# A change to a kernel

A Trainium2 kernel in raw Bass. Each change is traced through the code before it is run; then its result is given, and at the end why.

## The inputs

The reference program's inputs, by name, type and shape:

~~~text
x: float32 [6250, 128]
src: int32 [206250]
dst: int32 [206250]
edge_type_3: int32 [206250]
node_type_3: int32 [6250]
L0_gnn_W: float32 [128, 128]
L0_gnn_b: float32 [128]
L0_gnn_gamma: float32 [128]
L0_gnn_beta: float32 [128]
L1_gnn_W_e: float32 [3, 128, 128]
L1_gnn_b_e: float32 [3, 128]
L1_gnn_W_n: float32 [3, 128, 512]
L1_gnn_b_n: float32 [3, 128]
L2_gnn_eps: float32 [1]
L2_gnn_W1: float32 [128, 128]
L2_gnn_b1: float32 [128]
L2_gnn_g1: float32 [128]
L2_gnn_beta1: float32 [128]
L2_gnn_W2: float32 [128, 128]
L2_gnn_b2: float32 [128]
L2_gnn_g2: float32 [128]
L2_gnn_beta2: float32 [128]
L3_gnn_fc_w: float32 [128, 128]
L3_gnn_fc_b: float32 [128]
L3_gnn_f_lw: float32 [128, 128]
L3_gnn_f_lb: float32 [128]
L3_gnn_f_rw: float32 [128, 128]
L3_gnn_n_lw: float32 [128, 128]
L3_gnn_n_lb: float32 [128]
L3_gnn_n_rw: float32 [128, 128]
~~~

## The kernel

This version passes the check below. Parts that the changes do not touch are left out, as marked.

~~~python
import concourse.bass as bass
from concourse import mybir
from contextlib import ExitStack
class Chain:
    def __init__(self, eng, sem):
        self.eng, self.sem, self.done, self.turn = eng, sem, 0, 0
    def link(self, ins):
        ins.then_inc(self.sem, 1)
        self.done += 1
        self.eng.wait_ge(self.sem, self.turn + self.done)
    def enter(self, i, per_turn):
        self.before, self.per, self.turn = self.done, per_turn, i * per_turn
    def leave(self, turns):
        assert self.done - self.before == self.per, (self.done - self.before, self.per)
        self.done, self.turn = self.before + turns * self.per, 0
def gnn_resnorm_kernel(nc, x, edges, dst, node_type, mats, cols, rows, eps2, out):
    fp32, bf16, fp16 = mybir.dt.float32, mybir.dt.bfloat16, mybir.dt.float16
    fp8, u8, i16, i32 = mybir.dt.float8e4, mybir.dt.uint8, mybir.dt.int16, mybir.dt.int32
    ALU, ACT, AX = mybir.AluOpType, mybir.ActivationFunctionType, mybir.AxisListType
    N, D = x.shape
    E = edges.shape[0]
    T = 3
    P = 128
    NT = -(-N // P)
    NP = NT * P
    LASTN = N - (NT - 1) * P
    GT = 4
    NG = -(-NT // GT)
    WN = 2
    WE = 128
    SBW = P // WN
    NH = -(-NT // 2)
    KINDS = T + 1
    AC = KINDS * NT
    BW = 16
    NB = SBW // BW
    UW = 4
    UPB = SBW // UW
    FIELD = 256.0
    BYTE = 2.0 ** -9
    HEADS = 375
    HROW = E // HEADS
    ROWS_AT_ONCE = 5
    assert HEADS * HROW == E and NT % 2 == 1
    CI = 7
    NC = NT // CI
    PARTS = 2
    BN_EPS = LN_EPS = 1e-5
    XMAX = 11.5
    X_SCALE = 2.0 ** 11
    MAXCOUNT = 16.0
    EARLY = ["W"] + [f"We{t}" for t in range(T)] + [f"Wn{k}{t}" for k in range(T + 1) for t in range(T)]
    LATE = ["W1", "W2", "fc", "f_lw", "f_rw", "n_lw", "n_rw"]
    MAT = {n: i for i, n in enumerate(EARLY)} | {n: i for i, n in enumerate(LATE)}
    COL = {n: i for i, n in enumerate(
        ["b", "gamma", "beta", "b1", "g1", "beta1", "b2", "g2", "beta2", "f_lb", "n_lb", "fc_b"])}
    ALL = T
    PASSES = [ALL, 0, 1, 2, ALL, ALL, ALL]
    NPASS = len(PASSES)
    CH = 125
    NCH = E // CH
    assert NCH * CH == E
    table = nc.dram_tensor("table", (NP, PARTS, D), fp16, kind="Internal").ap()
    sums = nc.dram_tensor("sums", (NP, D), fp32, kind="Internal").ap()
    adj = nc.dram_tensor("adjacency", (KINDS, NT, P, NT * P), u8, kind="Internal").ap()
    ctx = ExitStack()
    with ctx:
        def sb(name, shape, dt):
            return ctx.enter_context(nc.sbuf_tensor(name, shape, dt))
        def sem(name):
            return ctx.enter_context(nc.semaphore(name))
        x_nm = sb("x_nm", [P, NT, D], fp32)
        feat = sb("feat", [P, 2, NP], fp32)
        xT, hT = feat[:, 0, :], feat[:, 1, :]
        stage = [feat[:, s, :].bitcast(fp8).rearrange("p (k i d) -> p k i d", k=KINDS, d=P) for s in range(2)]
        deg_row = sb("deg_row", [P, NP], fp32)
        z = sb("z", [P, NT, D], fp32)
        z_row = z[:, :, :].rearrange("p i d -> p (i d)")
        work = sb("work", [P, 10000], fp32)
        parts = work[:, 0:PARTS * NT * D // 2].bitcast(fp16).rearrange("p (s i d) -> p s i d", s=PARTS, d=D)
        scale = sb("scale", [P, T + 2, 2], fp32)
        bound = sb("bound", [P, 8], fp32)
        ring = sb("ring", [P, NC, GT, CI * P], u8)
        wts = sb("wts", [P, len(EARLY), D], fp32)
        cvec = sb("cvec", [P, len(COL)], fp32)
        rvec = sb("rvec", [1, 2, T * D], fp32)
        eps_c = sb("eps_c", [P, 1], fp32)
        ident = sb("ident", [P, P], fp32)
        ones = sb("ones", [P, P], fp32)
        ones_h = sb("ones_h", [P, P], fp16)
# ... lines 91 to 108 left out
        def of_ring(words):
            o[0] += words
            assert o[0] <= ring_f.shape[1]
            return ring_f[:, o[0] - words:o[0]]
# ... lines 113 to 120 left out
        c_dst, c_typ, c_dup, c_idf = (of_ring(1)[0:CH] for _ in range(4))
        zeros = of_ring(GT * P)
        sums_n = of_ring(GT * P).rearrange("p (i d) -> p i d", d=D)
        at = [0]
        def scratch(words):
            at[0] += words
            assert at[0] <= work.shape[1]
            return work[:, at[0] - words:at[0]]
        onehot = scratch(BW * (AC + P)).bitcast(fp16).rearrange("p (s n) -> p s n", s=2)
        OH_T, OH_A, OH_L = T * NT * BW, AC * BW, (AC + P) * BW
        keysT = scratch(4 * P // 2).bitcast(fp16).rearrange("p (a w) -> p a w", a=4)
        key_d = scratch(P)
        g3 = scratch(3 * WE).bitcast(i32)
        deg_acc, deg_max, deg_hi, deg_b = (scratch(NT) for _ in range(4))
        deg_i = scratch(NT).bitcast(i32)
        bnd = scratch(NH)
        cnt, cnt2, row_f = (scratch(NH) for _ in range(3))
        bnd_i, row_i = scratch(NH).bitcast(i32), scratch(NH).bitcast(i32)
        g3v = g3.rearrange("p (e a) -> p a e", a=3)
        lo_i, hi_i, dl, ge0, valid, key = (scratch(WE) for _ in range(6))
        kw = scratch(3 * WE).rearrange("p (a e) -> p a e", a=3)
        iota_r = scratch(AC * BW // 2).bitcast(fp16)
        bias_b = work[:, PARTS * NT * D // 2:PARTS * NT * D // 2 + 2 * T * D].rearrange("p (a d) -> p a d", a=2)
        square = work[:, PARTS * NT * D // 2 + 2 * T * D:PARTS * NT * D // 2 + 3 * T * D]
        f_flat = feat[:, :, :].rearrange("p a n -> p (a n)")
        iota_i = f_flat[:, 0:AC * BW].bitcast(i32)
        NR = 8
# ... lines 148 to 154 left out
        ps = ctx.enter_context(nc.psum_tensor("ps", [P, 8, 512], fp32))
        A_BANK, DEG_BANK, MISC = (0, 2, 4), 6, 7
        AGG, PROJ, SRC, XT, TR = (0, 1), 2, (2, 3), (4, 5), (6, 7)
        made = {}
        def S(signal, phase=""):
            name = f"{signal}{phase}"
            if name not in made:
                made[name] = ctx.enter_context(nc.semaphore(name))
            return made[name]
        block = ctx.enter_context(nc.Block())
        def gw(g):
            return min(GT * P, NP - g * GT * P)
        def cols_of(g):
            return slice(g * GT * P, g * GT * P + gw(g))
        def tiles_of(g):
            return range(GT * g, min(GT * (g + 1), NT))
        def banks_of(u):
            return A_BANK[u % 3 if u < UPB - 1 else 1]
        def bank(i, w=512):
            return ps[:, i, 0:w]
        def nodes(buf, g):
            return buf[:, GT * g:min(GT * (g + 1), NT), :].rearrange("p i d -> p (i d)")
        def in_turns(eng, one, then=None):
            one(0, 0, GT * P)
            one(1, 1, GT * P)
            if then:
                then()
            with eng.Fori(0, (NG - 3) // 2) as k:
                one(2 * k + 2, 0, GT * P)
                one(2 * k + 3, 1, GT * P)
            one(NG - 1, 0, gw(NG - 1))
        def hold(eng, signal, value):
            eng.wait_ge(signal, value)
            if not isinstance(value, int):
                eng.sem_inc(S("holds"), 1)
        def scale_of(p):
            k = {0: 0, 1: 1, 2: 2, 3: 3, 6: T + 1}.get(p)
            return (X_SCALE, 1.0 / (X_SCALE * BYTE)) if k is None else (scale[:, k, 0:1], scale[:, k, 1:2])
        def table_init(sp, n, ready, count):
            sp.wait_ge(ready, count)
            sp.wait_ge(S("zeros_ready"), 1)
            for k in range(PARTS):
                sp.dma_start(table[:, k, :].rearrange("(i p) d -> p i d", p=P), parts[:, k]).then_inc(S("init_done"), 16)
            for g in range(NG):
                sp.dma_start(sums[g * GT * P:g * GT * P + gw(g), :].rearrange("(i p) d -> p i d", p=P),
                             zeros[:, 0:gw(g)].rearrange("p (i d) -> p i d", d=D)).then_inc(S("init_done"), 16)
            sp.wait_ge(S("init_done"), 16 * (PARTS + NG) * (n + 1))
        def any_edges_sync(sp, n):
            sp.dma_start(c_edges, edges[0:CH, :]).then_inc(S("chunk_edges_in", n // 2), 16)
            with sp.Fori(1, NCH) as i:
                hold(sp, S("sums_put", n // 2), 16 * i + 16 * (n % 2 * NCH))
                sp.dma_start(c_edges, edges[bass.ds(i * CH, CH), :]).then_inc(S("chunk_edges_in", n // 2), 16)
            sp.wait_ge(S("sums_put", n // 2), 16 * (n % 2 + 1) * NCH)
        def any_edges_pool(pool, n, src, dst_col):
# ... lines 209 to 220 left out
        def any_edges_vector(dve, ch, n, kind, dst_col):
            with dve.Fori(0, NCH) as i:
# ... lines 223 to 239 left out
                ch.link(dve.tensor_tensor(c_new, c_old, bank(PROJ + 1)[0:CH, 0:D], ALU.add))
                dve.tensor_tensor(c_new, c_new, bank(PROJ + 1)[0:CH, D:2 * D], ALU.add).then_inc(S("chunk_new"), 1)
                dve.wait_ge(S("chunk_new"), i + (n * NCH + 1))
                ch.leave(NCH)
        def any_edges_tensor(pe, n):
            with pe.Fori(0, NCH) as i:
                pe.wait_ge(S("chunk_diag"), i + (n * NCH + 1))
                pe.matmul(bank(PROJ, CH)[0:CH], ones[0:CH, 0:CH], c_diag, start=True, stop=True).then_inc(S("chunk_spread"), 1)
                pe.wait_ge(S("chunk_sel"), i + (n * NCH + 1))
                pe.wait_ge(S("chunk_rows_in", n // 2), 16 * i + 16 * (n % 2 * NCH + 1))
                pe.matmul(bank(PROJ + 1)[0:CH, 0:PARTS * D], c_sel, c_rows, start=True, stop=True).then_inc(S("chunk_sum"), 1)
        def read_flag(eng):
            eng.wait_ge(S("flag_ready"), 1)
            return eng.value_load(flag[0:1, 0:1], min_val=0, max_val=1)
        def wait_sums(eng, p, g):
            eng.wait_ge(S("chunk_used"), NC * (NG * p + g + 1))
        @block.sync
        def _(sp):
# ... lines 258 to 269 left out
            def store(s, block_i):
                hold(sp, S("evacuated"), (block_i + 1) * UPB)
                sp.dma_start(adj[:, bass.ds(block_i, 1), :, :].rearrange("k o p n -> p (k o) n"),
                             stage[s].rearrange("p k i d -> p k (i d)").bitcast(u8)).then_inc(S("stored", s), 16)
            store(0, 0)
            with sp.Fori(0, NH - 1) as k:
                store(1, 2 * k + 1)
                store(0, 2 * k + 2)
            sp.wait_ge(S("stored", 0), 16 * NH)
            sp.wait_ge(S("stored", 1), 16 * NH)
            any_edges = read_flag(sp)
            with sp.If(any_edges > 0):
# ... lines 282 to 295 left out
            def load_sums(p, g, width, first):
                if not first:
                    hold(sp, S("chunk_used"), NC * (NG * p + g))
                sp.dma_start(sums_n[:, 0:width, :], sums[bass.ds(g * (GT * P), width * P), :]
                             .rearrange("(i p) d -> p i d", p=P)).then_inc(S("sums_in"), 16)
            def load(p, g, width, first=False):
                if isinstance(g, int) and g == 0:
                    with sp.If(any_edges > 0):
                        table_init(sp, 2 + p, S("parts_ready"), NG * (p + 1))
                        any_edges_sync(sp, 2 + p)
                    sp.nop()
                with sp.If(any_edges > 0):
                    load_sums(p, g, width, first)
                with sp.Else():
                    load_chunks(p, g, width, first)
                sp.nop()
            def load_chunks(p, g, width, first):
                for c in range(NC):
                    if not first:
                        hold(sp, S("chunk_used"), NC * (NG * p + g - 1) + c + 1)
                    sp.dma_start(ring[:, c, 0:width, :],
                                 adj[PASSES[p], bass.ds(GT * g, width), :, c * CI * P:(c + 1) * CI * P]
                                 .rearrange("b p n -> p b n")).then_inc(S("chunk_in", c), 16)
# ... lines 319 to 336 left out
        def _(pool):
            consts = S("consts")
            pool.memset(x_nm[:, NT - 1, :], 0.0).then_inc(consts, 1)
            pool.memset(nt_i[:, NT - 1:NT], 0).then_inc(consts, 1)
            pool.iota(bnd_i[:, :], pattern=[[P * WN, NH]], base=0, channel_multiplier=WN).then_inc(consts, 1)
            pool.memset(ones[:, :], 1.0).then_inc(consts, 1)
            pool.iota(iota_i, pattern=[[1, AC], [0, BW]], base=1, channel_multiplier=0).then_inc(consts, 1)
            pool.iota(probe_i[:, 0, :], pattern=[[1, int(MAXCOUNT)]], base=1, channel_multiplier=0).then_inc(consts, 1)
            pool.memset(ones_h[:, :], 1.0).then_inc(consts, 1)
            pool.memset(ident[:, :], 0.0).then_inc(consts, 1)
            pool.wait_ge(consts, 8)
# ... lines 348 to 371 left out
                for p in range(NPASS):
                    any_edges_pool(pool, 2 + p, 0, 1)
            pool.nop()
        @block.scalar
        def _(act):
            act.sem_inc(S("stored", 1), 16)
            def evacuate(s, block_i, u):
                hold(act, S("counts_ready"), block_i * UPB + u + 1)
                act.activation(
                    stage[s].rearrange("p k i d -> p (k i) d").bitcast(i16)[:, :, u * UW:(u + 1) * UW].rearrange("p c (b w) -> p b w c", w=2),
                    ps[:, banks_of(u):banks_of(u) + UW // 2, 0:2 * AC].rearrange("p b (w c) -> p b w c", w=2),
                    ACT.Copy).then_inc(S("evacuated"), 1)
            def copy_degree(block_i):
                act.wait_ge(S("degree_ready"), block_i + 1)
                act.activation(deg_row[:, bass.ds(block_i * P, P)], bank(MISC)[:, 3 * P:4 * P],
                               ACT.Copy, scale=1.0 / BYTE).then_inc(S("degree_copied"), 1)
            def block_of(s, block_i, stored_before):
                if stored_before is not None:
                    act.wait_ge(S("stored", s), stored_before)
                for u in range(UPB):
                    evacuate(s, block_i, u)
                    if u == 5 and stored_before is not None:
                        copy_degree(block_i - 1)
            block_of(0, 0, None)
            with act.Fori(0, NH - 1) as k:
                block_of(1, 2 * k + 1, 16 * k + 16)
                block_of(0, 2 * k + 2, 16 * k + 16)
            copy_degree(NT - 1)
            act.wait_ge(S("degree_inverse"), 1)
            act.activation(deg_out[:, :], deg_out[:, :], ACT.Sqrt).then_inc(S("degree_norm"), 1)
            def split(p, source):
                if p > 0:
                    wait_sums(act, p - 1, NG - 1)
                for j in range(NG):
                    src = source(j)
                    act.activation(nodes(parts[:, 0], j), src, ACT.Copy, scale=scale_of(p)[0]).then_inc(S("hi_ready"), 1)
            def of_tmp(p):
                def source(j):
                    act.wait_ge(S("src_ready", p), j + 1)
                    return tmp[:, j % 2, 0:gw(j)]
                return source
            def of_x(layer):
                def source(j):
                    act.wait_ge(S("x_ready", layer), j + 1)
                    return nodes(x_nm, j)
                return source
            def of_message(p):
                def source(j):
                    m = tmp[:, j % 2, 0:gw(j)]
                    act.wait_ge(S("bias_added"), j + 1 + NG * (p - 1))
                    act.activation(m, m, ACT.Relu).then_inc(S("src_ready", p), 1)
                    act.wait_ge(S("src_ready", p), j + 1)
                    return m
                return source
            def relu_x(g, b, w):
                act.activation(tmp[:, b, 0:w], xT[:, bass.ds(g * (GT * P), w)], ACT.Relu).then_inc(S("self_ready"), 1)
            def of_psum(p, func):
                def source(j):
                    act.wait_ge(S("src_in_psum"), j + 1 + NG * T)
                    if j >= 2:
                        act.wait_ge(S("parts_ready"), j - 1 + NG * p)
                    act.activation(tmp[:, j % 2, 0:gw(j)], bank(SRC[j % 2], gw(j)), func).then_inc(S("src_ready", p), 1)
                    act.wait_ge(S("src_ready", p), j + 1)
                    return tmp[:, j % 2, 0:gw(j)]
                return source
            def copy_aggregates(p, first=None, then=None):
                def one(g, b, w):
                    if not isinstance(g, int) or g > 0:
                        act.wait_ge(S("proj_done"), g + NG * p)
                    if first:
                        first(g, b, w)
                    wait_sums(act, p, g)
                    act.activation(agg_s[:, 0:w], bank(AGG[b], w), ACT.Copy, scale=scale_of(p)[1]).then_inc(S("agg_copied"), 1)
                in_turns(act, one, then)
            def to_feat(p, to, func, bias, unscale=1.0):
                def one(g, b, w):
                    act.wait_ge(S("proj_done"), g + 1 + NG * p)
                    if to is None:
                        if not isinstance(g, int) or g >= 2:
                            act.wait_ge(S("h_in_psum", 3), g - 1)
                        dest = tmp[:, b, 0:w]
                    else:
                        dest = to[:, bass.ds(g * (GT * P), w)]
                    act.activation(dest, bank(PROJ, w), func, bias=bias, scale=unscale).then_inc(S("proj_used"), 1)
                in_turns(act, one)
            def std(v, kind, n, count=1):
                act.wait_ge(S(f"{kind}_var_ready", n), count)
                act.activation(v, v, ACT.Sqrt).then_inc(S(f"{kind}_std_ready", n), 1)
            def bn_std(n):
                std(bn_a[:, 1:2], "bn", n)
            def bn_relu(n):
                bn_std(n)
                act.wait_ge(S("bn_ready"), n + 1)
                for g in range(NG):
                    act.activation(hT[:, cols_of(g)], hT[:, cols_of(g)], ACT.Relu, bias=bn_a[:, 5:6],
                                   scale=bn_a[:, 4:5]).then_inc(S("relu_done"), 1)
            def copy_xT(layer, by_group):
                if not by_group:
                    std(mv[:, :, 1], "ln", layer)
                for s in range(NG + 2):
                    if by_group and s < NG:
                        std(mv[:, GT * s:GT * s + len(tiles_of(s)), 1], "ln", layer, s + 1)
                    if s >= 2:
                        g = s - 2
                        act.wait_ge(S("xT_in_psum"), g + 1 + NG * layer)
                        act.activation(xT[:, cols_of(g)], bank(XT[g % 2], gw(g)), ACT.Copy).then_inc(S("xT_ready"), 1)
            act.wait_ge(S("cols_in"), 16)
            split(0, of_tmp(0))
            def degree_and_norms():
                act.wait_ge(S("degree_inverse"), 2)
                act.activation(z_row, deg_row[:, :], ACT.Sqrt).then_inc(S("degree_norm"), 1)
                act.wait_ge(S("norms_ready"), 1)
                act.activation(bound[:, 1:1 + T], bound[:, 1:1 + T], ACT.Sqrt).then_inc(S("norms_rooted"), 1)
            copy_aggregates(0, then=degree_and_norms)
            bn_relu(0)
# ... lines 487 to 503 left out
            act.wait_ge(S("norms_ready"), 2)
            act.activation(bound[:, 1:3], bound[:, 1:3], ACT.Sqrt).then_inc(S("norms_rooted"), 1)
            split(5, of_x(2))
            to_feat(5, hT, ACT.Relu, cvec[:, COL["f_lb"]:COL["f_lb"] + 1])
# ... lines 508 to 512 left out
        def _(dve):
# ... lines 514 to 519 left out
            def power_of_two(k):
                b, sc, inv = bound[:, 0:1], scale[:, k, 0:1], scale[:, k, 1:2]
                link(dve.tensor_scalar(b, b, 2.0 ** -80, None, op0=ALU.max))
                link(dve.tensor_scalar(inv.bitcast(i32), b.bitcast(i32), 0x7F800000, None, op0=ALU.bitwise_and))
                link(dve.tensor_scalar(sc.bitcast(i32), inv.bitcast(i32), -1.0, float(254 << 23), op0=ALU.mult, op1=ALU.add))
                link(dve.tensor_scalar(sc, sc, 2.0 ** 14, None, op0=ALU.mult))
                link(dve.tensor_scalar(inv, inv, 2.0 ** -14 / BYTE, None, op0=ALU.mult))
# ... lines 527 to 537 left out
            dve.tensor_reduce(bound[:, 1:2], x_nm[:, :, :].rearrange("p i d -> p (i d)"), axis=AX.X, op=ALU.max,
                              apply_absolute_value=True).then_inc(S("xmax_ready"), 1)
            dve.wait_ge(S("xmax_turned"), 1)
            dve.tensor_reduce(bound[0:1, 2:3], bank(0, P)[0:1, :], axis=AX.X, op=ALU.max).then_inc(S("xmax_ready"), 1)
            dve.wait_ge(S("xmax_spread"), 1)
            link(dve.tensor_copy(bound[:, 0:1], bank(1, 1)))
# ... lines 544 to 553 left out
            link(dve.scalar_tensor_tensor(probe_f[:, :], probe_i[:, 0, :], float(P * BYTE), bank(DEG_BANK, int(MAXCOUNT)),
                                          op0=ALU.mult, op1=ALU.not_equal))
            dve.tensor_reduce(bound[:, 7:8], probe_f[:, :], axis=AX.X, op=ALU.max).then_inc(S("probe_done"), 1)
            link(dve.memset(deg_acc[:, :], 0.0))
            link(dve.memset(deg_max[:, :], 0.0))
# ... lines 559 to 568 left out
                link(dve.tensor_tensor(dl, dl, valid, ALU.mult))
                dve.scalar_tensor_tensor(kw[:, 0, :], dl, 2.0 * P, kw[:, 0, :], op0=ALU.mult, op1=ALU.add)
                dve.scalar_tensor_tensor(kw[:, 2, :], hi_i.bitcast(i32), 1.0, valid, op0=ALU.add, op1=ALU.mult)
                dve.scalar_tensor_tensor(kw[:, 1, :], key, 1.0, valid, op0=ALU.add, op1=ALU.mult).then_inc(S("keys_ready"), 1)
            def next_gather(h):
                dve.wait_ge(S("keys_ready"), h)
                dve.tensor_copy(next_i[:, :], start_i[:, bass.ds(h, 1)]).then_inc(S("index_ready"), 1)
            def take_keys(h):
                dve.wait_ge(S("keys_in_psum"), h + 1)
                link(dve.tensor_scalar(key_d, bank(MISC, P), 2.0 * P, None, op0=ALU.is_ge))
                dve.tensor_scalar(keysT[:, 3, :], key_d, FIELD - 1.0, 1.0, op0=ALU.mult, op1=ALU.add)
                dve.scalar_tensor_tensor(keysT[:, 2, :], key_d, -2.0 * P, bank(MISC, P), op0=ALU.mult, op1=ALU.add)
                dve.tensor_copy(keysT[:, 0:2, :], bank(MISC)[:, P:3 * P].rearrange("p (a w) -> p a w", a=2)).then_inc(S("keys_taken"), 1)
                dve.wait_ge(S("keys_taken"), h + 1)
            def onehots(block_i, half, b):
                s = b % 2
                B = NB * block_i + b
                if not (isinstance(B, int) and B < 2):
                    dve.wait_ge(S("onehots_used"), B - 1)
                w = half * SBW + b * BW
                def columns(c0, c1):
                    return onehot[:, s, c0:c1].rearrange("p (c w) -> p c w", w=BW)
                def key(a, c0, c1):
                    return keysT[:, a, w:w + BW].unsqueeze(1).to_broadcast([P, (c1 - c0) // BW, BW])
                for a, c0, c1 in ((2, OH_A, OH_L), (0, 0, OH_T), (1, OH_T, OH_A)):
                    dve.tensor_tensor(columns(c0, c1), iota_r[:, 0:c1 - c0].rearrange("p (c w) -> p c w", w=BW),
                                      key(a, c0, c1), ALU.is_equal).then_inc(S("onehot_steps"), 1)
                dve.wait_ge(S("onehot_steps"), 3 * B + 1)
                ins = dve.tensor_tensor(columns(OH_A, OH_L), columns(OH_A, OH_L), key(3, OH_A, OH_L), ALU.mult)
                ins.then_inc(S("onehots_ready"), 1)
            def take_outdegrees(block_i, step):
                dve.wait_ge(S("onehots_used"), NB * (block_i + 1))
                step(dve.tensor_copy(deg_i, bank(DEG_BANK, NT)))
                step(dve.tensor_scalar(deg_i, deg_i, 8, None, op0=ALU.logical_shift_right))
                step(dve.scalar_tensor_tensor(deg_b, deg_i, 1.0 - FIELD, bank(DEG_BANK, NT), op0=ALU.mult, op1=ALU.add))
                dve.tensor_tensor(deg_acc[:, :], deg_acc[:, :], deg_b, ALU.add)
                dve.tensor_tensor(deg_max[:, :], deg_max[:, :], deg_b, ALU.max).then_inc(S("outdegrees_taken"), 1)
                dve.wait_ge(S("outdegrees_taken"), block_i + 1)
            window_keys(0)
            next_gather(1)
# ... lines 609 to 623 left out
                    if b == 0:
                        take_outdegrees(2 * k + 1, link)
                    if b == 1:
                        next_gather(k + 2)
                ch.leave(NH - 1)
            take_outdegrees(NT - 1, link)
            dve.tensor_copy(deg_out[:, :], deg_acc[:, :])
            dve.tensor_reduce(bound[:, 1:2], deg_acc, axis=AX.X, op=ALU.add)
            link(dve.tensor_reduce(bound[:, 2:3], deg_max, axis=AX.X, op=ALU.max))
            link(dve.tensor_scalar(bound[:, 2:3], bound[:, 2:3], MAXCOUNT, None, op0=ALU.is_gt))
            dve.tensor_tensor(bound[:, 2:3], bound[:, 2:3], bound[:, 7:8], ALU.add).then_inc(S("holds_counted"), 1)
            dve.wait_ge(S("holds_summed"), 1)
            link(dve.tensor_copy(bound[0:1, 4:6], bank(PROJ, 2)[0:1, :]))
            link(dve.tensor_scalar(bound[0:1, 4:5], bound[0:1, 4:5], float(E), None, op0=ALU.not_equal))
            link(dve.tensor_tensor(bound[0:1, 4:5], bound[0:1, 4:5], bound[0:1, 5:6], ALU.add))
            dve.tensor_scalar(flag[0:1, 0:1], bound[0:1, 4:5], 1.0, None, op0=ALU.min).then_inc(S("flag_ready"), 1)
            dve.wait_ge(S("degree_copied"), NT)
            any_edges = read_flag(dve)
            ach = Chain(dve, S("any_steps"))
            with dve.If(any_edges > 0):
                dve.memset(parts[:, 0], 1.0)
                dve.memset(parts[:, 1], 0.0).then_inc(S("ones_ready"), 1)
                dve.wait_ge(S("tri_ready"), 2)
                any_edges_vector(dve, ach, 0, ALL, 1)
                for g in range(NG):
                    dve.wait_ge(S("any_degree_turned"), g + 1)
                    dve.tensor_scalar(deg_row[:, cols_of(g)], bank(AGG[0], gw(g)), 1.0 / BYTE, None, op0=ALU.mult).then_inc(S("any_degree_taken"), 1)
                any_edges_vector(dve, ach, 1, ALL, 0)
                dve.wait_ge(S("any_outdegree_in"), 16)
# ... lines 653 to 658 left out
            for t in range(T):
                link(dve.tensor_scalar(nt_m[:, t, :], nt_i[:, :], float(t), None, op0=ALU.is_equal))
            def subtract(p, source):
                for j in range(NG):
                    src = source(j)
                    dve.wait_ge(S("hi_ready"), j + 1 + NG * p)
                    dve.scalar_tensor_tensor(nodes(parts[:, 1], j), src, scale_of(p)[0], nodes(parts[:, 0], j),
                                             op0=ALU.mult, op1=ALU.subtract).then_inc(S("parts_ready"), 1)
                any_sums(p)
            def of_tmp(p):
                def source(j):
                    dve.wait_ge(S("src_ready", p), j + 1)
                    return tmp[:, j % 2, 0:gw(j)]
                return source
            def scaled(j):
                def scale_x(j):
                    for n, i in enumerate(tiles_of(j)):
                        ins = dve.tensor_scalar(tmp[:, j % 2, n * P:(n + 1) * P], x_nm[:, i, :], deg_out[:, i:i + 1], None, op0=ALU.mult)
                    ins.then_inc(S("src_ready", 0), 1)
# ... lines 678 to 685 left out
            def stats_of(k, g, w):
                n = w if not isinstance(g, int) or g < NG - 1 else N - (NG - 1) * GT * P
                dve.bn_stats(stats[:, bass.ds(g, 1), :].rearrange("p o s -> p (o s)"),
                             hT[:, bass.ds(g * (GT * P), n)]).then_inc(S("stats_done", k), 1)
            def bn_scale(n, gamma, beta):
                dve.wait_ge(S("stats_done", n), NG)
                link(dve.bn_aggr(bn_a[:, 0:2], stats[:, 0:NG, :].rearrange("p g s -> p (g s)")))
                dve.tensor_scalar(bn_a[:, 1:2], bn_a[:, 1:2], BN_EPS, None, op0=ALU.add).then_inc(S("bn_var_ready", n), 1)
                dve.wait_ge(S("bn_std_ready", n), 1)
                link(dve.reciprocal(bn_a[:, 1:2], bn_a[:, 1:2]))
                link(dve.tensor_tensor(bn_a[:, 4:5], bn_a[:, 1:2], cvec[:, COL[gamma]:COL[gamma] + 1], ALU.mult))
                link(dve.tensor_tensor(bn_a[:, 3:4], bn_a[:, 0:1], bn_a[:, 4:5], ALU.mult))
                dve.tensor_tensor(bn_a[:, 5:6], cvec[:, COL[beta]:COL[beta] + 1], bn_a[:, 3:4], ALU.subtract).then_inc(S("bn_ready"), 1)
            def apart():
                dve.sem_inc(S("vector_holds"), 1)
            def tile(buf, i):
                return buf[:, i, :] if isinstance(i, int) else buf[:, bass.ds(i, 1), :].rearrange("p o d -> p (o d)")
            def node_stats(y, to, width):
                for n in range(width // P):
                    ins = dve.bn_stats(stats[:, n, :], y(n))
                link(ins)
                apart()
                for n in range(width // P):
                    ins = dve.bn_aggr(to(n), stats[:, n, :])
                link(ins)
            def normalize(layer, g):
                for i in tiles_of(g):
                    ins = dve.tensor_scalar(x_nm[:, i, :], x_nm[:, i, :], mv[:, i, 0:1], mv[:, i, 1:2],
                                            op0=ALU.subtract, op1=ALU.mult)
                ins.then_inc(S("x_ready", layer), 1)
# ... lines 716 to 739 left out
            def layer_norm(layer):
                dve.tensor_scalar(mv[:, :, 1], mv[:, :, 1], LN_EPS, None, op0=ALU.add).then_inc(S("ln_var_ready", layer), 1)
                dve.wait_ge(S("ln_std_ready", layer), 1)
                link(dve.reciprocal(mv[:, :, 1], mv[:, :, 1]))
                for g in range(NG):
                    normalize(layer, g)
                dve.wait_ge(S("x_ready", layer), NG)
            def plus_transposed(layer, times):
                def y(g):
                    dve.wait_ge(S("h_in_psum", layer), g + 1)
                    dve.scalar_tensor_tensor(nodes(x_nm, g), nodes(x_nm, g), times, bank(TR[g % 2], gw(g)),
                                             op0=ALU.mult, op1=ALU.add).then_inc(S("h_taken", layer), 1)
                return y
            def any_sums(p):
                with dve.If(any_edges > 0):
                    any_edges_vector(dve, ach, 2 + p, PASSES[p], 1)
                dve.nop()
# ... lines 757 to 780 left out
            def layer0_h(g, b, w):
                dve.wait_ge(S("proj_done"), g + 1)
                c = bass.ds(g * (GT * P), w)
                dve.tensor_tensor(hT[:, c], bank(PROJ, w), z_row[:, c], ALU.mult).then_inc(S("proj_used"), 1)
                dve.wait_ge(S("proj_used"), g + 1)
                dve.tensor_scalar(hT[:, c], hT[:, c], cvec[:, 0:1], None, op0=ALU.add).then_inc(S("h_ready", 0), 1)
                dve.wait_ge(S("h_ready", 0), g + 1)
                stats_of(0, g, w)
# ... lines 789 to 806 left out
                def add_bias(j):
                    n = gw(j) // P
                    dve.wait_ge(S("src_in_psum"), j + 1 + NG * t)
                    dve.tensor_tensor(tmp[:, j % 2, 0:gw(j)].rearrange("p (n d) -> p n d", d=D),
                                      bank(SRC[j % 2], gw(j)).rearrange("p (n d) -> p n d", d=D),
                                      bias_b[:, 0, t * D:(t + 1) * D].unsqueeze(1).to_broadcast([P, n, D]),
                                      ALU.add).then_inc(S("bias_added"), 1)
                def source(j):
                    if j == 0:
                        add_bias(0)
                    if j + 1 < NG:
                        if j > 0:
                            dve.wait_ge(S("parts_ready"), NG * (1 + t) + j)
                        add_bias(j + 1)
                    dve.wait_ge(S("src_ready", 1 + t), j + 1)
                    return tmp[:, j % 2, 0:gw(j)]
# ... lines 823 to 848 left out
            def of_x(j):
                return nodes(x_nm, j)
# ... lines 851 to 853 left out
            def plus_self(g, b, w):
                wait_sums(dve, 4, g)
                if not isinstance(g, int) or g > 0:
                    dve.wait_ge(S("proj_done"), g + NG * 4)
                dve.scalar_tensor_tensor(agg_s[:, 0:w], xT[:, bass.ds(g * (GT * P), w)], bn_a[:, 7:8], bank(AGG[b], w),
                                         op0=ALU.mult, op1=ALU.add).then_inc(S("agg_copied"), 1)
            def layer2(g, b, w):
                plus_self(g, b, w)
                if isinstance(g, int) and g == 0:
                    return
                dve.wait_ge(S("proj_used"), g + NG * 4)
                stats_of(1, g - 1, GT * P)
# ... lines 866 to 893 left out
                def mean(g, b, w):
                    wait_sums(dve, p, g)
                    if not isinstance(g, int) or g > 0:
                        dve.wait_ge(S("proj_done"), g + NG * p)
                    dve.scalar_tensor_tensor(agg_s[:, 0:w], bank(AGG[b], w), scale_of(p)[1],
                                             deg_row[:, bass.ds(g * (GT * P), w)],
                                             op0=ALU.mult, op1=ALU.mult).then_inc(S("agg_copied"), 1)
                def result(g, b, w):
                    dve.wait_ge(S("h_in_psum", 3), g + 1)
                    c = slice(GT * g, GT * g + w // P) if isinstance(g, int) else bass.ds(g * GT, w // P)
                    x_g = x_nm[:, c, :].rearrange("p i d -> p (i d)")
                    y = z_row[:, b * GT * P:b * GT * P + w]
                    dve.tensor_tensor(y, x_g, bank(TR[b], w), ALU.add).then_inc(S("h_taken", 3), 1)
                    dve.wait_ge(S("h_taken", 3), g + 3)
                    apart()
                    dve.tensor_copy(x_g, y)
                    node_stats(lambda n: y[:, n * P:(n + 1) * P], lambda n: mv_g[:, n, :], w)
                    link(dve.tensor_copy(mv[:, c, :], mv_g[:, 0:w // P, :]))
# ... lines 912 to 928 left out
        def _(pe):
            def mat(name):
                return wts[:, MAT[name], :]
            pe.wait_ge(S("consts"), 9)
            def transposes(buf, g, to):
                for n, i in enumerate(tiles_of(g)):
                    ins = pe.transpose(to[:, n * P:(n + 1) * P], buf(i), ident[:, :])
                return ins
            pe.wait_ge(S("heads_ready"), 1)
            pe.matmul(bank(MISC, HEADS), ones[0:1, :], head_f, start=True, stop=True).then_inc(S("heads_spread"), 1)
            pe.wait_ge(S("xmax_ready"), 1)
            pe.transpose(bank(0)[0:1, 0:P], bound[:, 1:2], ident[:, :]).then_inc(S("xmax_turned"), 1)
            pe.wait_ge(S("xmax_ready"), 2)
            pe.matmul(bank(1, 1), ones[0:1, :], bound[0:1, 2:3], start=True, stop=True).then_inc(S("xmax_spread"), 1)
            def turn_keys(h):
                pe.wait_ge(S("keys_ready"), h + 1)
                for a in range(3):
                    ins = pe.transpose(bank(MISC)[:, a * P:(a + 1) * P], kw[:, a, :], ident[:, :])
                ins.then_inc(S("keys_in_psum"), 1)
            def count(block_i, b):
                s = b % 2
                pe.wait_ge(S("onehots_ready"), NB * block_i + b + 1)
                place = onehot[:, s, 0:OH_A].rearrange("p (c w) -> p c w", w=BW)
                source = onehot[:, s, OH_A:OH_L].rearrange("p (c w) -> p c w", w=BW)
                for j in range(BW // UW):
                    u = b * (BW // UW) + j
                    if not (isinstance(block_i, int) and u < 3):
                        pe.wait_ge(S("evacuated"), block_i * UPB + {0: -3, 1: 0, 2: -1, UPB - 1: UPB - 2}.get(u, u - 2))
                    for w in range(UW):
                        o = ps[:, banks_of(u) + w // 2, w % 2 * AC:(w % 2 + 1) * AC]
                        ins = pe.matmul(o, source[:, :, j * UW + w], place[:, :, j * UW + w], start=True, stop=True)
                    ins.then_inc(S("counts_ready"), 1)
                    if b == 0 and j == 0 and not isinstance(block_i, int):
                        pe.wait_ge(S("outdegrees_taken"), block_i)
                    for w in range(j * UW, (j + 1) * UW):
                        last = pe.matmul(bank(DEG_BANK, NT), source[:, :, w], place[:, T * NT:, w],
                                         start=(b == 0 and w == 0), stop=(b == NB - 1 and w == BW - 1))
                last.then_inc(S("onehots_used"), 1)
            def indegree(s, block_i):
                hold(pe, S("evacuated"), (block_i + 1) * UPB)
                for i in range(NT):
                    ins = pe.matmul(bank(MISC)[:, 3 * P:4 * P], ones_h[:, :], stage[s][:, ALL, i, :], start=(i == 0), stop=(i == NT - 1))
                ins.then_inc(S("degree_ready"), 1)
            pe.wait_ge(S("probe_ready"), 1)
            pe.matmul(bank(DEG_BANK, int(MAXCOUNT)), ones_h[:, :], probe[:, :].bitcast(fp8), start=True, stop=True).then_inc(S("probe_done"), 1)
            turn_keys(0)
            pe.wait_ge(S("probe_done"), 2)
            for b in range(NB):
                count(0, b)
            with pe.Fori(0, NH - 1) as k:
                for b in range(NB):
                    count(2 * k + 1, b)
                    if b == 1:
                        indegree(0, 2 * k)
                    if b == 2:
                        pe.wait_ge(S("degree_copied"), 2 * k + 1)
                        turn_keys(k + 1)
                for b in range(NB):
                    count(2 * k + 2, b)
                    if b == 1:
                        indegree(1, 2 * k + 1)
            pe.wait_ge(S("degree_copied"), NT - 1)
            indegree(0, NT - 1)
            pe.wait_ge(S("holds_counted"), 1)
            pe.matmul(bank(PROJ, 2), ones[:, :], bound[:, 1:3], start=True, stop=True).then_inc(S("holds_summed"), 1)
            any_edges = read_flag(pe)
            with pe.If(any_edges > 0):
                any_edges_tensor(pe, 0)
                for g in range(NG):
                    pe.wait_ge(S("any_degree_in"), 16 * g + 16)
                    if g > 0:
                        pe.wait_ge(S("any_degree_taken"), g)
                    transposes(lambda i: sums_n[:, i % GT, :], g, bank(AGG[0])).then_inc(S("any_degree_turned"), 1)
                any_edges_tensor(pe, 1)
            pe.nop()
            def turn_sums(p, g, b, w):
                pe.wait_ge(S("sums_in"), 16 * g + 16 * (NG * p + 1))
                n = w // P
                pe.sem_inc(S("chunk_used"), NC - n)
                for i in range(n):
                    pe.transpose(bank(AGG[b])[:, i * P:(i + 1) * P], sums_n[:, i, :], ident[:, :]).then_inc(S("chunk_used"), 1)
            def aggregate(p, g, b, w):
                with pe.If(any_edges > 0):
                    turn_sums(p, g, b, w)
                with pe.Else():
                    multiply(p, g, b, w)
                pe.nop()
# ... lines 1016 to 1028 left out
            def turn_result(g, b, w):
                pe.wait_ge(S("proj_used"), g + 1 + NG * 6)
                pe.wait_ge(S("h_taken", 3), g + 1)
                for n in range(w // P):
                    ins = pe.transpose(bank(TR[b])[:, n * P:(n + 1) * P], tmp[:, b, n * P:(n + 1) * P], ident[:, :])
                ins.then_inc(S("h_in_psum", 3), 1)
# ... lines 1035 to 1039 left out
                def follow(g, b, w):
                    if then:
                        then(g, b, w)
# ... lines 1043 to 1058 left out
            def lagged(p, g, b, w, project):
                pe.wait_ge(S("agg_copied"), g + 1 + NG * p)
                if not isinstance(g, int) or g > 0:
                    pe.wait_ge(S("proj_used"), g + NG * p)
                project(g, b, w).then_inc(S("proj_done"), 1)
            def features_of(layer, g):
                pe.wait_ge(S("x_ready", layer), g + 1)
                if g >= 2:
                    pe.wait_ge(S("xT_ready"), g - 1 + NG * layer)
                transposes(lambda i: x_nm[:, i, :], g, bank(XT[g % 2])).then_inc(S("xT_in_psum"), 1)
            def turn_both(layer):
                for s in range(NG + 2):
                    if s < NG:
                        pe.wait_ge(S("relu_done"), s + 1 + NG * layer)
                        if s >= 2:
                            pe.wait_ge(S("h_taken", layer), s - 1)
                        transposes(lambda i: hT[:, i * P:(i + 1) * P], s, bank(TR[s % 2])).then_inc(S("h_in_psum", layer), 1)
                    if s >= 2:
                        features_of(layer, s - 2)
            pe.wait_ge(S("mats_in"), 16)
            pe.wait_ge(S("rows_in"), 16)
            pe.wait_ge(S("degree_copied"), NT)
            for n in range(2):
                ins = pe.matmul(bank(XT[n], T * D), ones[0:1, :], rvec[:, n, :], start=True, stop=True)
            ins.then_inc(S("biases_spread"), 1)
            pe.wait_ge(S("squares_ready"), 1)
            pe.matmul(bank(TR[0], T * D), ones[:, :], square, start=True, stop=True).then_inc(S("squares_summed"), 1)
            pe.wait_ge(S("biases_taken"), 1)
            run_pass(0, lambda g, b, w: pe.matmul(bank(PROJ, w), mat("W"), agg_s[:, 0:w], start=True, stop=True))
            turn_both(0)
            def node_update(t):
                def project(g, b, w):
                    if t == 0:
                        pe.wait_ge(S("self_ready"), g + 1)
                    terms = ([(0, tmp[:, b, :])] if t == 0 else []) + [(1 + t, agg_s)]
                    for n in range(w // P):
                        for j, (k, buf) in enumerate(terms):
                            m = MAT[f"Wn{k}0"]
                            ins = pe.matmul(ps[:, PROJ + n, 0:T * D], buf[:, n * P:(n + 1) * P],
                                            wts[:, m:m + T, :].rearrange("p m d -> p (m d)"),
                                            start=(j == 0), stop=(j == len(terms) - 1))
                    return ins
# ... lines 1101 to 1116 left out
            for g in range(NG):
                pe.wait_ge(S("relu_done"), g + 1 + NG)
                if g >= 2:
                    pe.wait_ge(S("h2_ready"), g - 1)
                pe.matmul(bank(SRC[g % 2], gw(g)), mat("W2"), hT[:, cols_of(g)], start=True, stop=True).then_inc(S("lin2_done"), 1)
            turn_both(2)
            def sage(p, terms, then=None):
                def project(g, b, w):
                    o = bank(PROJ, w)
                    c = bass.ds(g * (GT * P), w)
                    pe.matmul(o, mat(terms[0]), agg_s[:, 0:w], start=True, stop=False)
                    for n, (m, buf) in enumerate(terms[1:]):
                        ins = pe.matmul(o, mat(m), buf[:, c], start=False, stop=(n == len(terms) - 2))
                    return ins
                run_pass(p, project, then)
            pe.wait_ge(S("squares_ready"), 2)
            pe.matmul(bank(PROJ, 2 * D + 1), ones[:, :], square_l, start=True, stop=True).then_inc(S("squares_summed"), 1)
            pe.wait_ge(S("xT_ready"), NG * 3)
            sage(5, ["f_lw", ("f_rw", xT)])
# ... lines 1136 to 1141 left out
def kernel(**inputs):
# ... lines 1143 to 1148 left out
    D = a["x"].shape[1]
# ... lines 1150 to 1167 left out
    args = [nc.dram_tensor(n, v.shape, mybir.dt.from_np(v.dtype), kind="ExternalInput").ap() for n, v in arrays.items()]
    out = nc.dram_tensor("out", a["x"].shape, mybir.dt.float32, kind="ExternalOutput").ap()
# ... lines 1170 to 1173 left out
~~~

## The check

Each version is built for the chip and then run in the instruction-level simulator with its race detector on. The run must end, and the outputs must be finite and agree with the reference within bounds. A version can fail by a data race, a semaphore race, a deadlock, NaN or inf, wrong values, a read of memory that it has not written, or a refusal by the build. The simulator fills memory that was never written with NaN and refuses most reads of bytes that still belong to an earlier tile.

## Change 1, to the kernel above

~~~diff
--- before.py
+++ after.py
@@ -73,7 +73,8 @@
         feat = sb("feat", [P, 2, NP], fp32)
         xT, hT = feat[:, 0, :], feat[:, 1, :]
         stage = [feat[:, s, :].bitcast(fp8).rearrange("p (k i d) -> p k i d", k=KINDS, d=P) for s in range(2)]
-        deg_row = sb("deg_row", [P, NP], fp32)
+        deg_pairs = sb("deg_pairs", [P, NH * 2 * P], fp32)
+        deg_row = deg_pairs[:, 0:NP]
         z = sb("z", [P, NT, D], fp32)
         z_row = z[:, :, :].rearrange("p i d -> p (i d)")
         work = sb("work", [P, 10000], fp32)
@@ -130,6 +131,7 @@
         OH_T, OH_A, OH_L = T * NT * BW, AC * BW, (AC + P) * BW
         keysT = scratch(4 * P // 2).bitcast(fp16).rearrange("p (a w) -> p a w", a=4)
         key_d = scratch(P)
+        to_dst = scratch(P).bitcast(fp16).rearrange("p (w d) -> p w d", d=WN)
         g3 = scratch(3 * WE).bitcast(i32)
         deg_acc, deg_max, deg_hi, deg_b = (scratch(NT) for _ in range(4))
         deg_i = scratch(NT).bitcast(i32)
@@ -381,22 +383,21 @@
                     stage[s].rearrange("p k i d -> p (k i) d").bitcast(i16)[:, :, u * UW:(u + 1) * UW].rearrange("p c (b w) -> p b w c", w=2),
                     ps[:, banks_of(u):banks_of(u) + UW // 2, 0:2 * AC].rearrange("p b (w c) -> p b w c", w=2),
                     ACT.Copy).then_inc(S("evacuated"), 1)
-            def copy_degree(block_i):
-                act.wait_ge(S("degree_ready"), block_i + 1)
-                act.activation(deg_row[:, bass.ds(block_i * P, P)], bank(MISC)[:, 3 * P:4 * P],
-                               ACT.Copy, scale=1.0 / BYTE).then_inc(S("degree_copied"), 1)
-            def block_of(s, block_i, stored_before):
+            def copy_degree(h):
+                act.wait_ge(S("degree_ready"), h + 1)
+                act.activation(deg_pairs[:, bass.ds(h * (2 * P), 2 * P)], bank(MISC, 2 * P),
+                               ACT.Copy).then_inc(S("degree_copied"), 1)
+            def block_of(s, block_i, stored_before, pair=None):
                 if stored_before is not None:
                     act.wait_ge(S("stored", s), stored_before)
                 for u in range(UPB):
                     evacuate(s, block_i, u)
-                    if u == 5 and stored_before is not None:
-                        copy_degree(block_i - 1)
-            block_of(0, 0, None)
+                    if u == 5 and pair is not None:
+                        copy_degree(pair)
+            block_of(0, 0, None, 0)
             with act.Fori(0, NH - 1) as k:
                 block_of(1, 2 * k + 1, 16 * k + 16)
-                block_of(0, 2 * k + 2, 16 * k + 16)
-            copy_degree(NT - 1)
+                block_of(0, 2 * k + 2, 16 * k + 16, k + 1)
             act.wait_ge(S("degree_inverse"), 1)
             act.activation(deg_out[:, :], deg_out[:, :], ACT.Sqrt).then_inc(S("degree_norm"), 1)
             def split(p, source):
@@ -578,6 +579,8 @@
                 link(dve.tensor_scalar(key_d, bank(MISC, P), 2.0 * P, None, op0=ALU.is_ge))
                 dve.tensor_scalar(keysT[:, 3, :], key_d, FIELD - 1.0, 1.0, op0=ALU.mult, op1=ALU.add)
                 dve.scalar_tensor_tensor(keysT[:, 2, :], key_d, -2.0 * P, bank(MISC, P), op0=ALU.mult, op1=ALU.add)
+                dve.scalar_tensor_tensor(to_dst[:, :, 0], bank(MISC)[:, 2 * P:3 * P], 1.0, key_d, op0=ALU.is_ge, op1=ALU.subtract)
+                dve.tensor_copy(to_dst[:, :, 1], key_d)
                 dve.tensor_copy(keysT[:, 0:2, :], bank(MISC)[:, P:3 * P].rearrange("p (a w) -> p a w", a=2)).then_inc(S("keys_taken"), 1)
                 dve.wait_ge(S("keys_taken"), h + 1)
             def onehots(block_i, half, b):
@@ -633,11 +636,11 @@
             link(dve.tensor_scalar(bound[:, 2:3], bound[:, 2:3], MAXCOUNT, None, op0=ALU.is_gt))
             dve.tensor_tensor(bound[:, 2:3], bound[:, 2:3], bound[:, 7:8], ALU.add).then_inc(S("holds_counted"), 1)
             dve.wait_ge(S("holds_summed"), 1)
-            link(dve.tensor_copy(bound[0:1, 4:6], bank(PROJ, 2)[0:1, :]))
+            link(dve.tensor_copy(bound[0:1, 4:6], bank(DEG_BANK, 2)[0:1, :]))
             link(dve.tensor_scalar(bound[0:1, 4:5], bound[0:1, 4:5], float(E), None, op0=ALU.not_equal))
             link(dve.tensor_tensor(bound[0:1, 4:5], bound[0:1, 4:5], bound[0:1, 5:6], ALU.add))
             dve.tensor_scalar(flag[0:1, 0:1], bound[0:1, 4:5], 1.0, None, op0=ALU.min).then_inc(S("flag_ready"), 1)
-            dve.wait_ge(S("degree_copied"), NT)
+            dve.wait_ge(S("degree_copied"), NH)
             any_edges = read_flag(dve)
             ach = Chain(dve, S("any_steps"))
             with dve.If(any_edges > 0):
@@ -964,33 +967,30 @@
                         last = pe.matmul(bank(DEG_BANK, NT), source[:, :, w], place[:, T * NT:, w],
                                          start=(b == 0 and w == 0), stop=(b == NB - 1 and w == BW - 1))
                 last.then_inc(S("onehots_used"), 1)
-            def indegree(s, block_i):
-                hold(pe, S("evacuated"), (block_i + 1) * UPB)
-                for i in range(NT):
-                    ins = pe.matmul(bank(MISC)[:, 3 * P:4 * P], ones_h[:, :], stage[s][:, ALL, i, :], start=(i == 0), stop=(i == NT - 1))
-                ins.then_inc(S("degree_ready"), 1)
+            def indegree(h):
+                pe.wait_ge(S("keys_taken"), h + 1)
+                pe.matmul(bank(MISC, 2 * P), ones_h[:, :], to_dst.rearrange("p w d -> p (w d)"),
+                          start=True, stop=True).then_inc(S("degree_ready"), 1)
             pe.wait_ge(S("probe_ready"), 1)
             pe.matmul(bank(DEG_BANK, int(MAXCOUNT)), ones_h[:, :], probe[:, :].bitcast(fp8), start=True, stop=True).then_inc(S("probe_done"), 1)
             turn_keys(0)
             pe.wait_ge(S("probe_done"), 2)
             for b in range(NB):
                 count(0, b)
+                if b == 0:
+                    indegree(0)
             with pe.Fori(0, NH - 1) as k:
                 for b in range(NB):
                     count(2 * k + 1, b)
-                    if b == 1:
-                        indegree(0, 2 * k)
                     if b == 2:
-                        pe.wait_ge(S("degree_copied"), 2 * k + 1)
+                        pe.wait_ge(S("degree_copied"), k + 1)
                         turn_keys(k + 1)
                 for b in range(NB):
                     count(2 * k + 2, b)
-                    if b == 1:
-                        indegree(1, 2 * k + 1)
-            pe.wait_ge(S("degree_copied"), NT - 1)
-            indegree(0, NT - 1)
+                    if b == 0:
+                        indegree(k + 1)
             pe.wait_ge(S("holds_counted"), 1)
-            pe.matmul(bank(PROJ, 2), ones[:, :], bound[:, 1:3], start=True, stop=True).then_inc(S("holds_summed"), 1)
+            pe.matmul(bank(DEG_BANK, 2), ones[:, :], bound[:, 1:3], start=True, stop=True).then_inc(S("holds_summed"), 1)
             any_edges = read_flag(pe)
             with pe.If(any_edges > 0):
                 any_edges_tensor(pe, 0)
@@ -1077,7 +1077,7 @@
                         features_of(layer, s - 2)
             pe.wait_ge(S("mats_in"), 16)
             pe.wait_ge(S("rows_in"), 16)
-            pe.wait_ge(S("degree_copied"), NT)
+            pe.wait_ge(S("evacuated"), NT * UPB)
             for n in range(2):
                 ins = pe.matmul(bank(XT[n], T * D), ones[0:1, :], rvec[:, n, :], start=True, stop=True)
             ins.then_inc(S("biases_spread"), 1)
~~~

### Trace

**Step 1. The hunks, in order.**
- `deg_pairs` [P, NH*2*P] fp32 replaces the `deg_row` tensor, and `deg_row` becomes its first NP columns.
- `to_dst`, P words of `work` seen as fp16 [P, 128, 2], is inserted after `key_d`, so later scratch shifts by 128 words.
- ACT: `copy_degree(h)` copies 256 columns of MISC (bank 7) with no scale, NH times, at u == 5 of even blocks.
- DVE `take_keys`: two new writes into `to_dst` before the `keys_taken` increment.
- DVE: the hold count is read from DEG_BANK (6), and the `degree_copied` wait becomes NH.
- PE: `indegree(h)` is one matmul of `ones_h` with `to_dst`, after `keys_taken`. It moves to b == 0 of even blocks. The waits on `evacuated` inside it and on `degree_copied` NT-1 go.
- PE: the `holds_summed` matmul goes to DEG_BANK.
- PE: before the bias matmuls, `evacuated` NT*UPB replaces `degree_copied` NT.

**Step 2. Do the new counts mean the same thing?** `dl` is multiplied by `valid`, then `kw[:, 0]` gains 2P*dl. After the transposes partition = edge slot and column = window, and `key_d` is 1 where dl is 1. Columns 2P:3P hold `(hi + 1) * valid`, which is at least 1 exactly for valid slots. So `to_dst[..., 0]` = valid - d, and `to_dst[..., 1]` = d. Summing over 128 slots gives column 2w+d. `bnd_i` has pattern step P*WN = 256 and channel multiplier 2, so window w of h starts at node 256h + 2w, matching offset `h * (2 * P)`. The old path read fp8 bytes worth 2^-9 each and multiplied by 1/BYTE; the new values are whole counts, so dropping the scale is right. Values of at most 128 come from 0/1 terms in fp16 and sum in fp32. Same degree, same layout.

**Step 3. Where do the two layouts end?** NT is odd, so NH*2*P = NP + 128. For h = NH-1 the copy ends at NH*256, which is the tensor's end. The extra 128 columns are never read through `deg_row`. They come from MISC columns that `indegree`'s matmul has written for all 128 windows. Column sums do not mix windows, so they cannot disturb real nodes.

**Step 4. Are the new DVE operands legal?** `scalar_tensor_tensor(to_dst[:, :, 0], bank(MISC)[:, 2*P:3*P], 1.0, key_d, ...)` has one PSUM tensor input and one SBUF input, and its output is SBUF fp16 with step 2. The skill's limit of one PSUM tensor input for VectorE holds. `key_d` is written by a linked instruction, so its read has a wait. The matmul takes fp16 on both sides, N = 256, 1024 bytes in bank 7. Legal.

**Step 5. Does `keys_taken` cover `to_dst` for PE?** Only the last copy of `take_keys` increments. VectorE is a strict FIFO whose next operation, if held, starts after the pipe empties, and that copy comes after both writes. The kernel has the same shape in `kw`, where only the last write increments `keys_ready` for PE. PE's `indegree(h)` waits h+1, and `keys_taken` rises once per h. The writes are covered.

**Step 6. Can `take_keys(h+1)` overwrite `to_dst` under the matmul?** It waits `keys_in_psum` h+2. PE's `turn_keys(k+1)` waits `degree_copied` k+1, and that copy waited `degree_ready` k+1. For k = 0: matmul 0, copy 0, turn 1, take 1. The middle and last trips repeat this. Closed by `take_keys`'s wait on `keys_in_psum`, whose increment is on a PE transpose issued after the matmul.

**Step 7. Bank 7 now has its key columns overwritten.** `indegree(h)` starts after `keys_taken` h+1, by which every DVE read of MISC for h is done. ACT reads after `degree_ready`, and the next PE write is behind `degree_copied`. No DVE read falls in between, since `take_keys(h+1)` needs the later transposes. The accumulation open in DEG_BANK is in bank 6, so start=True in bank 7 leaves its bits alone.

**Step 8. Deadlock?** UPB = 16 and BW/UW = 4. Block 0, b = 0 gives u 0..3, then `indegree(0)`. ACT evacuates 0..5, for which PE must run b = 1: u = 7 needs `evacuated` 5, satisfied. ACT then waits `degree_ready` 1, already issued before b = 1. PE u = 8 needs `evacuated` 6, satisfied before the copy. In trip k, PE at b = 2 of block 2k+1 waits `degree_copied` k+1, made at u == 5 of block 2k. For the last trip k = NH-2, copy NH-1 falls at block NT-1, and the total is NH as DVE waits. No cycle appears.

**Step 9. Waits lost with the old `indegree`.** PE no longer reads `stage`, so ACT's reuse needs only `stored`, which is there. The bank reuse in `count` has its own values: u = 0 needs 16B-3 (bank 0 last used at u = 12), u = 1 needs 16B (u = 15), u = 2 needs 16B-1 (u = 14). These did not lean on `indegree`.

**Step 10. The end of counting.** `degree_copied` NH now only says that evacuation 5 of the last block is done; evacuations 6..15 may still read banks 0..5. Who writes those next? The hold matmul used bank 2, but now uses bank 6. It follows `holds_counted`, after DVE's last read of DEG_BANK, and DVE reads it after `holds_summed`. The later TR[0] write follows `flag_ready`, so it follows that read. The XT bias matmuls follow `evacuated` NT*UPB, the exact total. On the any-edges path PE writes banks 2 and 3 after `chunk_diag`. SP loads edges only after `stored` 16*NH on both slots, and those stores hold for every evacuation. The consumers of `chunk_edges_in` are partly left out, but c_edges is the data that chunk works on.

**Step 11. Is earlier DVE progress harmful in SBUF?** DVE may write `parts` and `bias_b`, which overlap `onehot` and `to_dst`. `take_outdegrees(NT - 1)` waited `onehots_used` for all blocks, and `degree_copied` NH implies the last `to_dst` read ended. Writes of hT by `layer0_h` need pass 0 aggregates, which need SP loads after `stored`. The place of `tmp` is left out. The fallback rewrite of `deg_row` comes after `degree_copied` NH.

**Step 12. Space and other waits.** `scratch` asserts against 10000 words. NT is odd and a multiple of 7, and `in_turns` needs odd NG; NT = 35 gives about 7740 words, NT = 49 about 9200. Both fit. SBUF grows by 512 bytes; the total cannot be formed. A `degree_copied` wait in a left-out line cannot be checked.

**Step 13. Weighing.** No fault was found. The riskiest new access is PE's writing of banks 4 and 5 while the last evacuations could be in flight, closed by `pe.wait_ge(S("evacuated"), NT * UPB)`. For `to_dst` the closing line is the `keys_in_psum` wait in `take_keys`. The forecast is a pass, with residual doubt over left-out lines.

Verdict before the run: it passes the check (chance of passing: 83 in 100).

### Result

The version passed the check.

## Why change 1 passed

A near version failed with a data race:

~~~text
PsumBankConflict: PSUM bank conflict (core 0): PE WRITE(ps) and the earlier Activation READ(ps) both use PSUM bank 2, partitions 0-31, and nothing orders them: the earlier instruction is Activation instruction #809 and engine PE is only synchronized with Activation instructions through #807.
Prior Instruction I-2035 : ACT Activation out=[dt.int16@feat_set+60:[[25088, 128], [1, 4], [64, 196]]] in=[dt.float32@ps_set+1024:[[4096, 128], [512, 2], [1, 392]], 0, 1, 0] func=ActivationFunctionType.Copy  update:S[evacuated]++1
[cut]
~~~

From that version to this one:

~~~diff
--- before.py
+++ after.py
@@ -637,5 +637,5 @@
             dve.tensor_tensor(bound[:, 2:3], bound[:, 2:3], bound[:, 7:8], ALU.add).then_inc(S("holds_counted"), 1)
             dve.wait_ge(S("holds_summed"), 1)
-            link(dve.tensor_copy(bound[0:1, 4:6], bank(PROJ, 2)[0:1, :]))
+            link(dve.tensor_copy(bound[0:1, 4:6], bank(DEG_BANK, 2)[0:1, :]))
             link(dve.tensor_scalar(bound[0:1, 4:5], bound[0:1, 4:5], float(E), None, op0=ALU.not_equal))
             link(dve.tensor_tensor(bound[0:1, 4:5], bound[0:1, 4:5], bound[0:1, 5:6], ALU.add))
@@ -991,5 +991,5 @@
                         indegree(k + 1)
             pe.wait_ge(S("holds_counted"), 1)
-            pe.matmul(bank(PROJ, 2), ones[:, :], bound[:, 1:3], start=True, stop=True).then_inc(S("holds_summed"), 1)
+            pe.matmul(bank(DEG_BANK, 2), ones[:, :], bound[:, 1:3], start=True, stop=True).then_inc(S("holds_summed"), 1)
             any_edges = read_flag(pe)
             with pe.If(any_edges > 0):
~~~

The change removes `indegree(0, NT - 1)`, and with it `hold(pe, S("evacuated"), (block_i + 1) * UPB)`. That wait had made PE see every evacuation before `bank(PROJ, 2)`, bank 2, was written. What remains is the wait in the last `count`: for u = 15 it asks for 14 evacuations, that is, u = 0..13. Evacuations 14 (banks 4, 5) and 15 (banks 2, 3) may still be reading.

The near version kept the hold matmul in bank 2. Its message fits exactly. The ACT read starts at `ps_set+1024` and spans two banks, and the output offset 60 = 15 * UW marks u = 15. PE is synchronized only through #807, which is u = 13, while the reader is #809.

This version writes `bank(DEG_BANK, 2)`, bank 6, which no evacuation reads. DVE's last reads of bank 6 precede `holds_counted`, and PE waits for that. DVE reads the sum from the same bank. The next PE writes to banks 4 and 5 stand behind `pe.wait_ge(S("evacuated"), NT * UPB)`.

The deciding rule is in the message and the Trainium skill's PSUM page: two engines on one bank and quadrant need an order, whatever the columns. On a chip the near version risks `PSUM_COLLISION` (not run).

The trace in hindsight. The forecast was right. Step 10 decided it: "The hold matmul used bank 2, but now uses bank 6". Step 13 names banks 4 and 5 as riskiest; the run shows that bank 2 was the near miss.

Step 10 is false in "evacuations 6..15 may still read banks 0..5": the last `count` waited for 14, so only 14 and 15 remain, on banks 2 to 5.

Step 11 is false in "`parts` and `bias_b`, which overlap `onehot` and `to_dst`": with AC = 196, `to_dst` ends at word 5696 and `bias_b` starts at 6272; only `parts` overlaps.

Step 5 rests on "starts after the pipe empties"; the Trainium skill's VectorE page calls that gap no data-visibility fence. The chip side is not run.

Steps 2, 10, 11 and 12 lean partly on left-out lines. The pass settles their doubts for the simulator only, and only on the paths that ran.

To carry over. When a block that held a wait is removed, find each later PSUM write on that engine, work out the last evacuation its remaining waits cover, and check that the written bank is outside those still being read.
